# A change to a kernel

A Trainium2 kernel in raw Bass. Each change is traced through the code before it is run; then its result is given, and at the end why.

## The inputs

From the reference program:

~~~python
kernel_name = 'mk_decoder_postln_d1_seqx_r4_56c701'
~~~

The reference program's inputs, by name, type and shape:

~~~text
x: float32 [1, 2048, 256]
ctx_1024: float32 [1, 1601, 256]
L0_attn_Wq: float32 [64, 256]
L0_attn_Wk: float32 [64, 256]
L0_attn_Wv: float32 [64, 256]
L0_attn_Wo: float32 [256, 64]
L0_xattn_Wq: float32 [256, 1024]
L0_xattn_Wkv: float32 [256, 2048]
L0_xattn_Wout: float32 [1024, 256]
L0_xattn_bout: float32 [256]
L0_ffn_w1_w: float32 [1024, 256]
L0_ffn_w1_s: float32 [1024]
L0_ffn_w2_w: float32 [1024, 256]
L0_ffn_w2_s: float32 [1024]
L0_ffn_h1_w: float32 [1024, 1024]
L0_ffn_h1_s: float32 [1024]
L0_ffn_h2_w: float32 [1024, 1024]
L0_ffn_h2_s: float32 [1024]
L0_ffn_w3_w: float32 [256, 1024]
L0_ffn_w3_s: float32 [256]
~~~

## The kernel

This version passes the check below. Parts that the changes do not touch are left out, as marked.

~~~python
from contextlib import ExitStack
import concourse.bass as bass
from concourse import mybir
ALU = mybir.AluOpType
ACT = mybir.ActivationFunctionType
AX = mybir.AxisListType
F32 = mybir.dt.float32
F32R = mybir.dt.float32r
I32 = mybir.dt.int32
P = 128
S = 2048
SC = 1601
D = 256
DK = D // P
KH = 64
INNER = 1024
IK = INNER // P
F = 1024
FK = F // P
T = 512
CHUNKS = S // T
MEAN_TILE = -(-SC // P)
TT = T // P
LAST_CTX = MEAN_TILE + 1 - (CHUNKS - 1) * TT
LAST_KEYS = SC - (CHUNKS - 1) * T
assert 0 < LAST_CTX <= TT
EPS = 1e-5
DEN_EPS = 1e-6
W1, W2, H1, H2, W3 = 0, DK * F, 2 * DK * F, 2 * DK * F + FK * F, 2 * DK * F + 2 * FK * F
WCOLS = W3 + FK * D
EARLY = 2 * CHUNKS
ECOLS = H2 // EARLY
LATE = 10
LCOLS = (WCOLS - H2) // LATE
assert ECOLS * EARLY == H2 and LCOLS * LATE == WCOLS - H2
PIECES = EARLY + LATE
PAIRS = 3
GATE_SLOTS = FK
HID_SLOTS = FK // 2
OUT_SLOTS = TT // 2
SLOTS = GATE_SLOTS + 2 * HID_SLOTS + OUT_SLOTS
TILES = 3 * FK
HF = 3
LAST_PARTS = [(0, 2), (2, 3), (3, 4)]
STORES = CHUNKS - 1 + len(LAST_PARTS)
WARM_UP = 2
LO_PIECES = GATE_SLOTS + 2 * HID_SLOTS * 4 + OUT_SLOTS * 4
assert SLOTS % PAIRS == 0 and TILES % HF == 0 and LCOLS == F
def decoder_layer(nc, x_tok, x_feat, ctx_feat, wqkv_d, wo_d, wv_d, wout_d, bout_d, ffn_w, scales_d, w3s_d, out):
    with ExitStack() as ctx:
        def sem(name):
            return ctx.enter_context(nc.semaphore(name))
        def keep(name, shape, dt=F32):
            return ctx.enter_context(nc.sbuf_tensor(name, shape, dt))
        W = keep("W", [P, WCOLS], F32R)
# ... lines 56 to 70 left out
        def area(stack):
            return lambda name, shape, dt=F32: stack.enter_context(nc.sbuf_tensor(name, shape, dt))
# ... lines 73 to 84 left out
                wvo = sb("wvo", [P, DK, D])
# ... lines 86 to 122 left out
        ps = ctx.enter_context(nc.psum_tensor("ps", [P, 8, 512], F32))
        QK, KV, SC_B, ND_B, Y_B, U_B = 0, 1, 2, 3, 4, 6
# ... lines 125 to 138 left out
        got_scales, got_w3s = sem("got_scales"), sem("got_w3s")
        got_stage = [sem("got_stage0"), sem("got_stage1")]
        got_late = [sem("got_late0"), sem("got_late1")]
        got_again, stored = sem("got_again"), sem("stored")
        ident_zero, ident_made = sem("ident_zero"), sem("ident_made")
        mask_one, mask_made = sem("mask_one"), sem("mask_made")
        zeros_made, dve_consts = sem("zeros_made"), sem("dve_consts")
        wvo_done, qkv_done, sd_done, u_done = sem("wvo_done"), sem("qkv_done"), sem("sd_done"), sem("u_done")
        num_done, den_done, y_done, tr_done, flag_sum = sem("num_done"), sem("den_done"), sem("y_done"), sem("tr_done"), sem("flag_sum")
        wvo_copied, qkv_acted, u_copied = sem("wvo_copied"), sem("qkv_acted"), sem("u_copied")
        num_copied, x2T_copied, w_rounded = sem("num_copied"), sem("x2T_copied"), sem("w_rounded")
        x2_kept = sem("x2_kept")
        x1_made, x2_made, ctx_summed = sem("x1_made"), sem("x2_made"), sem("ctx_summed")
# ... lines 152 to 155 left out
        mv_made = [sem(f"mv{i}_made") for i in (1, 2, 3)]
        w_looked, weights_looked, flag_made = sem("w_looked"), sem("weights_looked"), sem("flag_made")
        ub_made = sem("ub_made")
        pool_consts, pool_step = sem("pool_consts"), sem("pool_step")
# ... lines 160 to 171 left out
        def _(sp):
            sp.dma_start(xT[:, 0, :], x_feat[0][:, 0, :]).then_inc(got_xT, 16)
            sp.dma_start(xT[:, 1:DK, :], x_feat[0][:, 1:DK, :]).then_inc(got_xT_rest, 16)
            for half in range(2):
                k = slice(half * IK // 2, (half + 1) * IK // 2)
                sp.dma_start(wv[:, k, :], wv_d[:, k, :]).then_inc(got_wv[half], 16)
                sp.dma_start(wout[:, k, :], wout_d[:, k, :]).then_inc(got_wout[half], 16)
            def load_piece(n, i):
                sp.dma_start(stage[i][:, :], ffn_w[:, bass.ds((2 * n + i) * ECOLS, ECOLS)]).then_inc(got_stage[i], 16)
            def load_xT(n):
                sp.wait_ge(qkv_done, n)
                sp.dma_start(xT[:, :, :], x_feat[bass.ds(n, 1)].rearrange("a p k t -> (a p) k t")).then_inc(got_xT, 16)
            def load_ctx(n, cols=T):
                sp.wait_ge(u_done, n)
                sp.wait_ge(ctx_summed, n)
                sp.dma_start(ctx_chunk[:, :, 0:cols], ctx_feat[:, :, bass.ds(n * T, cols)]).then_inc(got_ctx, 16)
            def keep_x2(n):
                sp.wait_ge(x2_made, n + 1)
                sp.dma_start(x2_all[:, bass.ds(n, 1), :].rearrange("p a c -> p (a c)"),
                             x2[:, :, :].rearrange("p t d -> p (t d)")).then_inc(x2_kept, 16)
            def chunk(n, ctx_cols=T, xT_left=True, first=False, last=False):
                if xT_left:
                    load_xT(n + 2)
                if not first:
                    sp.wait_ge(w_looked, 2 * n)
                    load_piece(n, 1)
                if not last:
                    load_ctx(n + 1, ctx_cols)
                    sp.wait_ge(res1_made, n + 1)
                    sp.dma_start(xt[:, :, :], x_tok[bass.ds(n + 1, 1)].rearrange("a p t d -> (a p) t d")).then_inc(got_xt, 16)
                    sp.wait_ge(w_looked, 2 * n + 1)
                    load_piece(n + 1, 0)
                if not first and not last:
                    keep_x2(n - 1)
            load_piece(0, 0)
            load_xT(1)
            load_piece(0, 1)
            chunk(0, first=True)
            with sp.Fori(1, CHUNKS - 2) as n:
                chunk(n)
            chunk(CHUNKS - 2, ctx_cols=LAST_KEYS, xT_left=False)
            chunk(CHUNKS - 1, xT_left=False, last=True)
            sp.wait_ge(res1_made, CHUNKS)
            for i in range(LATE):
                if i in (2, 4):
                    keep_x2(CHUNKS - 3 + i // 2)
                if i >= 2:
                    sp.wait_ge(w_looked, EARLY + i - 1)
                c = H2 + i * LCOLS
                sp.dma_start(late_stage[i % 2][:, :], ffn_w[:, c:c + LCOLS]).then_inc(got_late[i % 2], 16)
            def store(n, made, c0, c1):
                sp.wait_ge(out_made, made)
                sp.dma_start(out[bass.ds(n, 1), :, c0:c1].rearrange("a p c -> (a p) c"),
                             fin[:, c0 // D:c1 // D, :].rearrange("p t d -> p (t d)")).then_inc(stored, 16)
            def stores_of_last(made):
                for part, (t0, t1) in enumerate(LAST_PARTS):
                    store(CHUNKS - 1, made + part, t0 * D, t1 * D)
            with sp.Fori(0, CHUNKS - 1) as n:
                store(n, n + 1, 0, TT * D)
            stores_of_last(CHUNKS)
            gates = ffn_w[:, W1:H1].rearrange("p (k o) -> p k o", o=F)
            hidden = [ffn_w[:, h:h + FK * F].rearrange("p (k o) -> p k o", o=F) for h in (H1, H2)]
            def lo_pieces():
                for m in range(GATE_SLOTS):
                    yield gates[:, :, m * P:(m + 1) * P]
                for w in hidden:
                    for m in range(FK):
                        for k in (0, FK // 2):
                            yield w[:, k:k + FK // 2, m * P:(m + 1) * P]
                for _ in range(OUT_SLOTS):
                    for k in range(0, FK, 2):
                        yield ffn_w[:, W3 + k * D:W3 + (k + 2) * D]
            def load_again(n):
                for i, piece in enumerate(lo_pieces()):
                    if i or n is not CHUNKS:
                        sp.wait_ge(lo_made, LO_PIECES * (n - CHUNKS) + i)
                    dst = w_again[:, :]
                    if len(piece.shape) == 3:
                        dst = dst.rearrange("p (k o) -> p k o", o=P)
                    sp.dma_start(dst, piece).then_inc(got_again, 16)
                    if i == GATE_SLOTS + HID_SLOTS * 4 and n is not CHUNKS:
                        store(n - 1 - CHUNKS, n + STORES - CHUNKS, 0, TT * D)
            sp.wait_ge(flag_made, 1)
            finer = sp.value_load(flag[0:1, 0:1], min_val=0, max_val=1)
            with sp.If(finer > 0):
                sp.wait_ge(stored, 16 * STORES)
                load_again(CHUNKS)
# ... lines 259 to 265 left out
        def _(pool):
# ... lines 267 to 278 left out
            def factors(which, n, done, c0=0, c1=TT):
# ... lines 280 to 286 left out
                nc.gpsimd.tensor_tensor(rstd[which][:, cols], rstd[which][:, cols], minus_half[:, cols],
                                        ALU.pow).then_inc(norm_ready[which] if last else pool_step, 1)
                if not last:
                    pool.wait_ge(pool_step, done + 2)
                    nc.gpsimd.tensor_tensor(shift[which][:, cols], shift[which][:, cols], rstd[which][:, cols],
                                            ALU.mult).then_inc(norm_ready[which], 1)
            def add_bias(n):
                pool.wait_ge(u_copied, n + 1)
                nc.gpsimd.tensor_tensor(ub[:, :, :], ub[:, :, :], bout[:, :].unsqueeze(1).to_broadcast([P, TT, D]),
                                        ALU.add).then_inc(ub_made, 1)
            def both_factors(n):
                factors(0, n, 4 * n)
                factors(1, n, 4 * n + 2)
            pool.wait_ge(got_bout, 16)
            add_bias(0)
            with pool.Fori(1, CHUNKS) as n:
                both_factors(n - 1)
                add_bias(n)
            both_factors(CHUNKS - 1)
            def third_norms(done):
                with pool.Fori(0, CHUNKS - 1) as n:
                    factors(2, done + n, 4 * CHUNKS + done + n)
                for part, (t0, t1) in enumerate(LAST_PARTS):
                    n = done + CHUNKS - 1 + part
                    factors(2, n, 4 * CHUNKS + n, t0, t1)
            third_norms(0)
            pool.wait_ge(flag_made, 1)
            finer = pool.value_load(flag[0:1, 0:1], min_val=0, max_val=1)
            with pool.If(finer > 0):
                third_norms(STORES)
        @block.scalar
        def _(act):
# ... lines 319 to 325 left out
            act.dma_start(xt[:, :, :], x_tok[0]).then_inc(got_xt, 16)
            def qkv_parts(m, first=False):
                act.wait_ge(qkv_done, m + 1)
                nc.scalar.activation(e_qk[:, :], ps[:, QK, :], ACT.Exp)
                nc.scalar.activation(r_qk[:, :], ps[:, QK, :], ACT.Relu)
                nc.scalar.activation(e_k[:, :, :], kv_ps[:, :, 0:KH], ACT.Exp)
                nc.scalar.activation(r_k[:, :, :], kv_ps[:, :, 0:KH], ACT.Relu)
                if not first:
                    act.wait_ge(num_done, m)
                nc.scalar.copy(kv1[:, :, KH:2 * KH], kv_ps[:, :, KH:2 * KH]).then_inc(qkv_acted, 1)
            def round_piece(n, i):
                act.wait_ge(got_stage[i], 16 * (n + 1))
                nc.scalar.copy(W[:, bass.ds((2 * n + i) * ECOLS, ECOLS)], stage[i][:, :]).then_inc(w_rounded, 1)
            def round_late(i):
                act.wait_ge(got_late[i % 2], 16 * (i // 2 + 1))
                c = H2 + i * LCOLS
                nc.scalar.copy(W[:, c:c + LCOLS], late_stage[i % 2][:, :]).then_inc(w_rounded, 1)
            def first_norm(n):
                act.wait_ge(norm_ready[0], n + 1)
                for t in range(TT):
                    a = nc.scalar.activation(res1[:, t, :], res1[:, t, :], ACT.Identity, scale=rstd[0][:, t:t + 1],
                                             bias=shift[0][:, t:t + 1])
                a.then_inc(x1_made, 1)
            def second_norm(n, first=False):
                act.wait_ge(tr_done, n + 1)
                if not first:
                    act.wait_ge(x2_kept, 16 * n)
                act.wait_ge(norm_ready[1], n + 1)
                for t in range(TT):
                    a = nc.scalar.activation(x2[:, t, :], res2[:, t, :], ACT.Identity, scale=rstd[1][:, t:t + 1],
                                             bias=shift[1][:, t:t + 1])
                a.then_inc(x2_made, 1)
            def sum_ctx(n, keys=T, first=False):
                act.wait_ge(got_ctx, 16 * (n + 1))
                if not first:
                    act.wait_ge(ctx_summed, n)
                for k in range(DK):
                    a = nc.scalar.activation(ctx_again[:, k, 0:keys], ctx_chunk[:, k, 0:keys], ACT.Copy,
                                             accum_out=ctx_sums[:, k, bass.ds(n, 1)])
                a.then_inc(ctx_summed, 1)
            def keep_x2T(n):
                act.wait_ge(tr_done, n + 2)
                for k in range(DK):
                    c = nc.scalar.copy(x2T_all[:, k, bass.ds(n * T, T)], x2T_ps[k])
                c.then_inc(x2T_copied, 1)
            def chunk(n, step):
                last = step == CHUNKS - 1
                sum_ctx(n, LAST_KEYS if last else T, first=step == 0)
                if step >= 2 and not last:
                    second_norm(n - 2, first=step == 2)
                act.wait_ge(elu_made, n + 1)
                if not last:
                    qkv_parts(n + 1)
                act.wait_ge(num_done, n + 1)
                nc.scalar.copy(numT[:, :], numT_ps).then_inc(num_copied, 1)
                if last:
                    act.wait_ge(x2T_copied, 3)
                    split_x_hi(0)
                    second_norm(n - 2)
                if step >= 1:
                    first_norm(n - 1)
                if not last:
                    round_piece(n, 0)
                act.wait_ge(u_done, n + 1)
                if step >= 1:
                    act.wait_ge(res2_made, n)
                if not last:
                    nc.scalar.copy(ub[:, :, :], u_ps).then_inc(u_copied, 1)
                    round_piece(n, 1)
                else:
                    nc.scalar.copy(ub[:, 0:LAST_CTX, :], u_ps[:, 0:LAST_CTX, :])
                    mean_u = u_ps[:, LAST_CTX - 1, :].unsqueeze(1).to_broadcast([P, TT - LAST_CTX, D])
                    nc.scalar.copy(ub[:, LAST_CTX:TT, :], mean_u).then_inc(u_copied, 1)
                if step >= 2 and not last:
                    keep_x2T(n - 2)
            def split_x_hi(n):
                nc.scalar.copy(xs[0][:, :, :], x2T_all[:, :, bass.ds(n * T, T)]).then_inc(xs_hi_made, 1)
            qkv_parts(0, first=True)
            act.wait_ge(wvo_done, 1)
            for c in range(DK):
                cp = nc.scalar.copy(wvo[:, c, :], wvo_ps[c])
            cp.then_inc(wvo_copied, 1)
            chunk(0, 0)
            chunk(1, 1)
            with act.Fori(2, CHUNKS - 1) as n:
                chunk(n, 2)
            chunk(CHUNKS - 1, CHUNKS - 1)
            def hi(n, tile):
                h = h1 if tile // FK != 1 else h2
                nc.scalar.copy(h[0][:, tile % FK, :], hf[tile % HF][:, :]).then_inc(hi_made, 1)
            def ffn(n, base=0, first=False, last=False):
                for m in range(GATE_SLOTS + 1):
                    if m < GATE_SLOTS:
                        act.wait_ge(slot_done, SLOTS * n + m + 1)
                        if m >= HF:
                            act.wait_ge(h_ready, TILES * n + m - HF + 1)
                        nc.scalar.activation(hf[m % HF][:, :], ps[:, 2 * (m % PAIRS), :], ACT.Silu,
                                             scale=scales[:, m:m + 1]).then_inc(silu_made, 1)
                    if m:
                        act.wait_ge(gate_made, GATE_SLOTS * n + m)
                        hi(n, m - 1)
                    if first and m == 5:
                        round_piece(CHUNKS - 1, 0)
                    if first and m == GATE_SLOTS:
                        keep_x2T(CHUNKS - 3)
                        round_piece(CHUNKS - 1, 1)
                        second_norm(CHUNKS - 2)
                        first_norm(CHUNKS - 1)
                for layer in range(2):
                    if layer == 1 and not last:
                        act.wait_ge(slot_done, SLOTS * n + GATE_SLOTS)
                        split_x_hi(n + 1 - base)
                    for j in range(HID_SLOTS):
                        slot = GATE_SLOTS + layer * HID_SLOTS + j
                        act.wait_ge(slot_done, SLOTS * n + slot + 1)
                        for b in range(2):
                            tile = FK * (layer + 1) + 2 * j + b
                            act.wait_ge(h_ready, TILES * n + tile - HF + 1)
                            s = FK * (layer + 2) + 2 * j + b
                            nc.scalar.activation(hf[tile % HF][:, :], ps[:, 2 * (slot % PAIRS) + b, :], ACT.Gelu,
                                                 scale=scales[:, s:s + 1]).then_inc(gelu_made, 1)
                        if first and layer == 0 and j == 0:
                            act.wait_ge(res2_made, CHUNKS)
                        if first and layer == 0 and j == HID_SLOTS - 1:
                            act.wait_ge(x2_kept, 16 * CHUNKS)
                        for b in range(2):
                            tile = FK * (layer + 1) + 2 * j + b
                            act.wait_ge(gelu_made, 2 * FK * n + tile - FK + 1)
                            hi(n, tile)
                        if first and layer == 0 and j == 1:
                            second_norm(CHUNKS - 1)
                        if first and layer == 0:
                            round_late(2 * j)
                            round_late(2 * j + 1)
                            if j == 0:
                                keep_x2T(CHUNKS - 2)
                            if j == 2:
                                keep_x2T(CHUNKS - 1)
                        if first and layer == 1 and j < 2:
                            round_late(2 * HID_SLOTS + j)
            act.wait_ge(got_scales, 16)
            ffn(0, first=True)
            with act.Fori(1, CHUNKS - 1) as n:
                ffn(n)
            ffn(CHUNKS - 1, last=True)
            act.wait_ge(flag_made, 1)
            finer = act.value_load(flag[0:1, 0:1], min_val=0, max_val=1)
            with act.If(finer > 0):
                split_x_hi(0)
                with act.Fori(CHUNKS, 2 * CHUNKS - 1) as n:
                    ffn(n, base=CHUNKS)
                ffn(2 * CHUNKS - 1, base=CHUNKS, last=True)
        @block.vector
        def _(dve):
# ... lines 480 to 484 left out
            def elu(m):
                dve.wait_ge(qkv_acted, m + 1)
                nc.vector.scalar_tensor_tensor(qT[:, :], e_qk[0:KH, :], 1.0, r_qk[0:KH, :], ALU.min, ALU.add)
                nc.vector.scalar_tensor_tensor(kT[:, :], e_qk[KH:P, :], 1.0, r_qk[KH:P, :], ALU.min, ALU.add)
                nc.vector.scalar_tensor_tensor(kv1[:, :, 0:KH], e_k[:, :, :], 1.0, r_k[:, :, :],
                                               ALU.min, ALU.add).then_inc(elu_made, 1)
            def look(g, source, c, cols):
                dve.wait_ge(w_rounded, g + 1)
                nc.vector.scalar_tensor_tensor(source[:, :], source[:, :], 1.0, W[:, bass.ds(c, cols)].bitcast(F32),
                                               ALU.mult, ALU.not_equal,
                                               accum_out=unequal[:, bass.ds(g, 1)]).then_inc(w_looked, 1)
            def look_early(n, i):
                look(2 * n + i, stage[i], (2 * n + i) * ECOLS, ECOLS)
            def look_late(i):
                look(EARLY + i, late_stage[i % 2], H2 + i * LCOLS, LCOLS)
            def moments(which, n, src, tiles=range(TT)):
                for t in tiles:
                    s = nc.vector.bn_stats(stats[:, t, :], src[:, t, :])
                s.then_inc(stats_made[which], 1)
                dve.wait_ge(dve_consts, 1)
                dve.wait_ge(stats_made[which], n + 1)
                for t in tiles:
                    s = nc.vector.bn_aggr(mv[which][:, t, :], stats[:, t, :])
                s.then_inc(mv_made[which], 1)
            def scores(n, first=False):
                dve.wait_ge(sd_done, n + 1)
                nc.vector.tensor_tensor(sT[:, :, :], s_ps, mask[:, :, :], ALU.mult).then_inc(sT_made, 1)
                if not first:
                    dve.wait_ge(state_step, (TT + 1) * n)
                    nc.vector.tensor_copy(state[:, 0, :], state[:, TT, :]).then_inc(state_step, 1)
                else:
                    nc.vector.memset(state[:, 0, :], 0.0).then_inc(state_step, 1)
                for t in range(TT):
                    dve.wait_ge(state_step, (TT + 1) * n + t + 1)
                    nc.vector.tensor_tensor(state[:, t + 1, :], delta_ps[:, t, :], state[:, t, :],
                                            ALU.add).then_inc(state_step, 1)
            def fill_mean():
                dve.wait_ge(ctx_summed, CHUNKS)
                nc.vector.tensor_reduce(ctx_sum[:, :], ctx_sums[:, :, :], axis=AX.X, op=ALU.add).then_inc(mean_step, 1)
                dve.wait_ge(mean_step, 1)
                nc.vector.tensor_scalar(ctx_mean[:, :], ctx_sum[:, :], 1.0 / SC, None, ALU.mult).then_inc(mean_step, 1)
                dve.wait_ge(mean_step, 2)
                rows = LAST_CTX * P - LAST_KEYS
                for k in range(DK):
                    s = nc.vector.tensor_copy(ctx_chunk[:, k, LAST_KEYS:LAST_CTX * P],
                                              ctx_mean[:, k:k + 1].to_broadcast([P, rows]))
                s.then_inc(tail_filled, 1)
            def second_residual(n, first=False):
                dve.wait_ge(x1_made, n + 1)
                dve.wait_ge(ub_made, n + 1)
                if not first:
                    dve.wait_ge(x2_made, n)
                nc.vector.tensor_tensor(res2[:, :, :], res1[:, :, :], ub[:, :, :], ALU.add).then_inc(res2_made, 1)
            def second_moments(n):
                dve.wait_ge(res2_made, n + 1)
                moments(1, n, res2)
            def denominators(n, last=False):
                dve.wait_ge(den_done, n + 1)
                nc.vector.tensor_scalar(den[:, :], den_ps[last], DEN_EPS, None, ALU.add).then_inc(den_step, 1)
                dve.wait_ge(den_step, 2 * n + 1)
                nc.vector.reciprocal(rden[:, :], den[:, :]).then_inc(den_step, 1)
                dve.wait_ge(den_step, 2 * n + 2)
            def first_residual(n):
                dve.wait_ge(y_done, n + 1)
                dve.wait_ge(got_xt, 16 * (n + 1))
                for t in range(TT):
                    s = nc.vector.scalar_tensor_tensor(res1[:, t, :], y_ps[:, t, :], rden[:, t:t + 1], xt[:, t, :],
                                                       ALU.mult, ALU.add)
                s.then_inc(res1_made, 1)
            def first_moments(n):
                dve.wait_ge(res1_made, n + 1)
                moments(0, n, res1)
            def chunk(n, step):
                if step:
                    look_early(n - 1, 0)
                    first_moments(n - 1)
                    look_early(n - 1, 1)
                dve.wait_ge(num_done, n + 1)
                elu(n + 1)
                if step:
                    second_residual(n - 1, first=step == 1)
                scores(n + 1)
                denominators(n)
                if step:
                    second_moments(n - 1)
                first_residual(n)
            def last_chunk(n):
                first_moments(n - 1)
                fill_mean()
                split_x_lo(0, 0)
                denominators(n, last=True)
                look_early(n - 1, 0)
                second_residual(n - 1)
                dve.wait_ge(res2_made, CHUNKS - 1)
                first_residual(n)
                second_moments(n - 1)
            def split_x_lo(n, chunk_of_x):
                dve.wait_ge(xs_hi_made, n + 1)
                nc.vector.tensor_tensor(xs[1][:, :, :], x2T_all[:, :, bass.ds(chunk_of_x * T, T)],
                                        xs[0][:, :, :].bitcast(F32), ALU.subtract).then_inc(xs_ready, 1)
            elu(0)
            dve.wait_ge(mask_made, 1)
            scores(0, first=True)
            chunk(0, 0)
            chunk(1, 1)
            with dve.Fori(2, CHUNKS - 1) as n:
                chunk(n, 2)
            last_chunk(CHUNKS - 1)
            def lo(n, tile):
                h = h1 if tile // FK != 1 else h2
                dve.wait_ge(hi_made, TILES * n + tile + 1)
                nc.vector.tensor_tensor(h[1][:, tile % FK, :], hf[tile % HF][:, :],
                                        h[0][:, tile % FK, :].bitcast(F32), ALU.subtract).then_inc(h_ready, 1)
            gates_w = W[:, W1:H1].rearrange("p (k o) -> p k o", o=F)
            hidden_w = [W[:, h:h + FK * F].rearrange("p (k o) -> p k o", o=F) for h in (H1, H2)]
            def third_norm(n, count, t0, t1, step):
                tiles = range(t0, t1)
                if step == 0:
                    resid = x2_all[:, bass.ds(n, 1), t0 * D:t1 * D].rearrange("p a (t d) -> p (a t) d", d=D)
                    nc.vector.tensor_tensor(fin[:, t0:t1, :], fin[:, t0:t1, :], resid, ALU.add).then_inc(out_added, 1)
                    dve.wait_ge(out_added, count)
                    moments(2, count - 1, fin, tiles)
                else:
                    dve.wait_ge(norm_ready[2], count)
                    for t in tiles:
# ... lines 610 to 612 left out
            def ffn(n, finer=False, first=False, last=False):
                base, extra = (CHUNKS, STORES - CHUNKS) if finer else (0, 0)
                def weights_lo(i, hi_part):
                    dve.wait_ge(got_again, 16 * (LO_PIECES * (n - base) + i + 1))
                    if i:
                        dve.wait_ge(lo_used, LO_PIECES * (n - base) + i)
                    a, b = w_again[:, :], w_lo[:, :]
                    if len(hi_part.shape) == 3:
                        a, b = (v.rearrange("p (k o) -> p k o", o=P) for v in (a, b))
                    nc.vector.tensor_tensor(b, a, hi_part.bitcast(F32), ALU.subtract).then_inc(lo_made, 1)
                for m in range(GATE_SLOTS + 1):
# ... lines 624 to 627 left out
                        nc.vector.scalar_tensor_tensor(hf[m % HF][:, :], ps[:, 2 * (m % PAIRS) + 1, :],
                                                       scales[:, FK + m:FK + m + 1], hf[m % HF][:, :],
                                                       ALU.mult, ALU.mult).then_inc(gate_made, 1)
                    if m:
                        lo(n, m - 1)
                    if first and not finer and m == 1:
                        look_early(CHUNKS - 2, 1)
                if first and not finer:
                    first_moments(CHUNKS - 1)
                    look_early(CHUNKS - 1, 0)
                    look_early(CHUNKS - 1, 1)
                    second_residual(CHUNKS - 1)
                    second_moments(CHUNKS - 1)
                i = GATE_SLOTS
                for layer in range(2):
                    if layer == 1 and not last:
                        split_x_lo(n + 1, n + 1 - base)
                    for j in range(HID_SLOTS):
# ... lines 646 to 658 left out
                        if not first and layer == 0 and j < 2:
                            third_norm(n - 1 - base, n + extra, 0, TT, step=j)
                def take_output(part, t0, t1):
                    if part == 0 and not (first and not finer):
# ... lines 663 to 666 left out
                    if whole:
                        dve.wait_ge(slot_done, SLOTS * n + slot + 1)
                    else:
                        dve.wait_ge(tile_done, n + 1)
                    nc.vector.tensor_tensor(fin[:, t0:t1, :], ps[:, bank:bank + t1 - t0, 0:D],
                                            w3s[:, :].unsqueeze(1).to_broadcast([P, t1 - t0, D]),
                                            ALU.mult).then_inc(out_read if whole else tile_read, 1)
                    if last and whole:
                        dve.wait_ge(out_read, OUT_SLOTS * n + t0 // 2 + 1)
                    elif last:
                        dve.wait_ge(tile_read, n // CHUNKS + 1)
                    if last:
                        third_norm(n - base, n + extra + part + 1, t0, t1, step=0)
                for part, (t0, t1) in enumerate(LAST_PARTS if last else ((0, 2), (2, 4))):
                    if finer and t0 % 2 == 0:
# ... lines 682 to 689 left out
            ffn(0, first=True)
            dve.wait_ge(w_looked, PIECES)
            nc.vector.tensor_reduce(unequal_sum[:, :], unequal[:, :], axis=AX.X, op=ALU.add).then_inc(weights_looked, 1)
            with dve.Fori(1, CHUNKS - 1) as n:
                ffn(n)
            dve.wait_ge(flag_sum, 1)
            nc.vector.tensor_scalar(flag[:, :], flag_ps, 0.0, None, ALU.is_gt).then_inc(flag_made, 1)
            ffn(CHUNKS - 1, last=True)
            dve.wait_ge(flag_made, 1)
            finer = dve.value_load(flag[0:1, 0:1], min_val=0, max_val=1)
            with dve.If(finer > 0):
                split_x_lo(CHUNKS, 0)
                ffn(CHUNKS, finer=True, first=True)
                with dve.Fori(CHUNKS + 1, 2 * CHUNKS - 1) as n:
                    ffn(n, finer=True)
                ffn(2 * CHUNKS - 1, finer=True, last=True)
        @block.tensor
        def _(pe):
            def qkv(m, first=False):
                pe.wait_ge(got_xT, 16 * (m + 1))
                for k in range(DK):
                    if first and k == 1:
                        pe.wait_ge(got_xT_rest, 16)
                    nc.tensor.matmul(ps[:, QK, :], wqkv[:, k, 0:2 * KH], xT[:, k, :], start=(k == 0), stop=(k == DK - 1))
                for t in range(TT):
                    for k in range(DK):
                        mm = nc.tensor.matmul(kv_ps[:, t, :], xT[:, k, t * P:(t + 1) * P], wqkv[:, k, KH:3 * KH],
                                              start=(k == 0), stop=(k == DK - 1))
                mm.then_inc(qkv_done, 1)
            def transposes(n):
                pe.wait_ge(x2_made, n + 1)
                for k in range(DK):
                    for t in range(TT):
                        mm = nc.tensor.transpose(x2T_ps[k][:, t * P:(t + 1) * P], x2[:, t, k * P:(k + 1) * P], ident[:, :])
                mm.then_inc(tr_done, 1)
            def scores(n, first=False):
                pe.wait_ge(elu_made, n + 1)
                if not first:
                    pe.wait_ge(num_copied, n)
                for t in range(TT):
                    nc.tensor.matmul(s_ps[:, t, :], kT[:, t * P:(t + 1) * P], qT[:, t * P:(t + 1) * P], start=True, stop=True)
                for t in range(TT):
                    mm = nc.tensor.matmul(delta_ps[:, t, :], kv1[:, t, 0:KH], kv1[:, t, KH:2 * KH + 1], start=True, stop=True)
                mm.then_inc(sd_done, 1)
            def cross_attention(n, step):
                pe.wait_ge(got_ctx, 16 * (n + 1))
                if step == CHUNKS - 1:
                    pe.wait_ge(tail_filled, 1)
                if step:
                    pe.wait_ge(u_copied, n)
                    pe.wait_ge(x2T_copied, n)
                for t in range(LAST_CTX if step == CHUNKS - 1 else TT):
                    for k in range(DK):
                        mm = nc.tensor.matmul(u_ps[:, t, :], ctx_chunk[:, k, t * P:(t + 1) * P], wvo[:, k, :],
                                              start=(k == 0), stop=(k == DK - 1))
                mm.then_inc(u_done, 1)
            def chunk(n, step):
                last = step == CHUNKS - 1
                if step and not last:
                    pe.wait_ge(den_step, 2 * n - 1)
                if not last:
                    qkv(n + 1)
                pe.wait_ge(sT_made, n + 1)
                pe.wait_ge(state_step, (TT + 1) * (n + 1))
                for t in range(TT):
                    cols = slice(t * P, (t + 1) * P)
                    nc.tensor.matmul(numT_ps[:, cols], kv1[:, t, KH:2 * KH + 1], sT[:, t, :], start=True, stop=False)
                    mm = nc.tensor.matmul(numT_ps[:, cols], state[:, t, :], qT[:, cols], start=False, stop=True)
                mm.then_inc(num_done, 1)
                if not last:
                    cross_attention(n, step)
                if not last:
                    scores(n + 1)
                pe.wait_ge(num_copied, n + 1)
                for t in range(TT):
                    cols = slice(t * P, (t + 1) * P)
                    mm = nc.tensor.matmul(den_ps[last][:, t:t + 1], numT[:, cols], den_pick[:, :], start=True, stop=True)
                mm.then_inc(den_done, 1)
                if step:
                    pe.wait_ge(res1_made, n)
                for t in range(TT):
                    cols = slice(t * P, (t + 1) * P)
                    mm = nc.tensor.matmul(y_ps[:, t, :], numT[0:KH, cols], wo[:, :], start=True, stop=True)
                mm.then_inc(y_done, 1)
                if last:
                    cross_attention(n, step)
                if step >= 2 and not last:
                    pe.wait_ge(u_copied, n + 1)
                    transposes(n - 2)
            pe.sem_inc(tr_done, 1)
            pe.wait_ge(zeros_made, 1)
            for _ in range(WARM_UP):
                nc.tensor.matmul(ps[:, U_B, :], sT[:, 0, :], sT[:, :, :].rearrange("p t c -> p (t c)"), start=True, stop=True)
            pe.wait_ge(got_wqkv, 16)
            qkv(0, first=True)
            for half in range(2):
                pe.wait_ge(got_wv[half], 16)
# ... lines 787 to 791 left out
            mm.then_inc(wvo_done, 1)
            pe.wait_ge(dve_consts, 1)
            scores(0, first=True)
            pe.wait_ge(wvo_copied, 1)
            pe.wait_ge(ident_made, 1)
            pe.wait_ge(got_wo, 16)
            chunk(0, 0)
            chunk(1, 1)
            with pe.Fori(2, CHUNKS - 1) as n:
                chunk(n, 2)
            chunk(CHUNKS - 1, CHUNKS - 1)
            def ffn(n, finer=False, first=False):
                def bank(slot, b):
                    return ps[:, 2 * (slot % PAIRS) + b, :]
                def pair_free(slot):
                    if slot == 0:
                        pass
# ... lines 809 to 814 left out
                    elif slot < PAIRS + GATE_SLOTS:
                        pe.wait_ge(gate_made, GATE_SLOTS * n + slot - PAIRS + 1)
                    else:
                        pe.wait_ge(gelu_made, 2 * FK * n + 2 * (slot - PAIRS - GATE_SLOTS + 1))
                def weights_in(pieces):
                    if first:
                        pe.wait_ge(w_rounded, pieces)
                piece = LO_PIECES * (n - CHUNKS)
                pe.wait_ge(xs_ready, n + 1)
                weights_in(-(-H1 // ECOLS))
                for m in range(GATE_SLOTS):
                    pair_free(m)
                    if finer:
                        pe.wait_ge(lo_made, piece + 1)
                        piece += 1
                        for b in range(2):
                            for k in range(DK):
                                c = (DK * b + k) * P
                                for part in range(2):
                                    mm = nc.tensor.matmul(bank(m, b), w_lo[:, c:c + P], xs[part][:, k, :],
                                                          start=(k == 0 and part == 0), stop=False)
                        mm.then_inc(lo_used, 1)
                    for b, w in enumerate((W1, W2)):
# ... lines 838 to 912 left out
            pe.wait_ge(weights_looked, 1)
            nc.tensor.matmul(flag_ps, unequal_sum[:, :], ones[:, :], start=True, stop=True).then_inc(flag_sum, 1)
            ffn(CHUNKS - 1)
            pe.wait_ge(flag_made, 1)
# ... lines 917 to 920 left out
_IN = ["x_tok", "x_feat", "ctx_feat", "wqkv", "wo", "wv", "wout", "bout", "ffn_w", "scales", "w3s"]
def kernel(x, ctx_1024, L0_attn_Wq, L0_attn_Wk, L0_attn_Wv, L0_attn_Wo, L0_xattn_Wq, L0_xattn_Wkv, L0_xattn_Wout,
# ... lines 923 to 927 left out
    def features_on_partitions(a):
        a = np.asarray(a)
        return a.reshape(-1, P, a.shape[1]).transpose(1, 0, 2)
# ... lines 931 to 948 left out
    args = [nc.dram_tensor("in_" + name, arrays[name].shape, mybir.dt.from_np(arrays[name].dtype), kind="ExternalInput").ap() for name in _IN]
    out = nc.dram_tensor("layer_out", (CHUNKS, P, TT * D), F32, kind="ExternalOutput").ap()
# ... lines 951 to 955 left out
~~~

## The check

Each version is built for the chip and then run in the instruction-level simulator with its race detector on. The run must end, and the outputs must be finite and agree with the reference within bounds. A version can fail by a data race, a semaphore race, a deadlock, NaN or inf, wrong values, a read of memory that it has not written, or a refusal by the build. The simulator fills memory that was never written with NaN and refuses most reads of bytes that still belong to an earlier tile.

## Change 1, to the kernel above

~~~diff
--- before.py
+++ after.py
@@ -28,7 +28,7 @@
 DEN_EPS = 1e-6
 W1, W2, H1, H2, W3 = 0, DK * F, 2 * DK * F, 2 * DK * F + FK * F, 2 * DK * F + 2 * FK * F
 WCOLS = W3 + FK * D
-EARLY = 2 * CHUNKS
+EARLY = CHUNKS + 4
 ECOLS = H2 // EARLY
 LATE = 10
 LCOLS = (WCOLS - H2) // LATE
@@ -176,8 +176,8 @@
                 k = slice(half * IK // 2, (half + 1) * IK // 2)
                 sp.dma_start(wv[:, k, :], wv_d[:, k, :]).then_inc(got_wv[half], 16)
                 sp.dma_start(wout[:, k, :], wout_d[:, k, :]).then_inc(got_wout[half], 16)
-            def load_piece(n, i):
-                sp.dma_start(stage[i][:, :], ffn_w[:, bass.ds((2 * n + i) * ECOLS, ECOLS)]).then_inc(got_stage[i], 16)
+            def load_piece(g, i):
+                sp.dma_start(stage[i][:, :], ffn_w[:, bass.ds(g * ECOLS, ECOLS)]).then_inc(got_stage[i], 16)
             def load_xT(n):
                 sp.wait_ge(qkv_done, n)
                 sp.dma_start(xT[:, :, :], x_feat[bass.ds(n, 1)].rearrange("a p k t -> (a p) k t")).then_inc(got_xT, 16)
@@ -189,29 +189,30 @@
                 sp.wait_ge(x2_made, n + 1)
                 sp.dma_start(x2_all[:, bass.ds(n, 1), :].rearrange("p a c -> p (a c)"),
                              x2[:, :, :].rearrange("p t d -> p (t d)")).then_inc(x2_kept, 16)
-            def chunk(n, ctx_cols=T, xT_left=True, first=False, last=False):
+            def chunk(n, stage_in=1, ctx_cols=T, xT_left=True, first=False, last=False):
                 if xT_left:
                     load_xT(n + 2)
-                if not first:
-                    sp.wait_ge(w_looked, 2 * n)
-                    load_piece(n, 1)
                 if not last:
                     load_ctx(n + 1, ctx_cols)
                     sp.wait_ge(res1_made, n + 1)
                     sp.dma_start(xt[:, :, :], x_tok[bass.ds(n + 1, 1)].rearrange("a p t d -> (a p) t d")).then_inc(got_xt, 16)
-                    sp.wait_ge(w_looked, 2 * n + 1)
-                    load_piece(n + 1, 0)
+                    sp.wait_ge(w_looked, n + 4)
+                    load_piece(n + 5, stage_in)
                 if not first and not last:
                     keep_x2(n - 1)
             load_piece(0, 0)
+            load_piece(1, 1)
             load_xT(1)
-            load_piece(0, 1)
+            for g in range(2, 5):
+                sp.wait_ge(w_looked, g - 1)
+                load_piece(g, g % 2)
             chunk(0, first=True)
-            with sp.Fori(1, CHUNKS - 2) as n:
-                chunk(n)
-            chunk(CHUNKS - 2, ctx_cols=LAST_KEYS, xT_left=False)
+            for n in range(1, CHUNKS - 2):
+                chunk(n, stage_in=(n + 5) % 2)
+            chunk(CHUNKS - 2, stage_in=(CHUNKS + 3) % 2, ctx_cols=LAST_KEYS, xT_left=False)
             chunk(CHUNKS - 1, xT_left=False, last=True)
             sp.wait_ge(res1_made, CHUNKS)
+            sp.wait_ge(u_done, CHUNKS)
             for i in range(LATE):
                 if i in (2, 4):
                     keep_x2(CHUNKS - 3 + i // 2)
@@ -333,9 +334,11 @@
                 if not first:
                     act.wait_ge(num_done, m)
                 nc.scalar.copy(kv1[:, :, KH:2 * KH], kv_ps[:, :, KH:2 * KH]).then_inc(qkv_acted, 1)
-            def round_piece(n, i):
-                act.wait_ge(got_stage[i], 16 * (n + 1))
-                nc.scalar.copy(W[:, bass.ds((2 * n + i) * ECOLS, ECOLS)], stage[i][:, :]).then_inc(w_rounded, 1)
+            def round_piece(g, i, turn):
+                act.wait_ge(got_stage[i], 16 * (turn + 1))
+                nc.scalar.copy(W[:, bass.ds(g * ECOLS, ECOLS)], stage[i][:, :]).then_inc(w_rounded, 1)
+            def round_early(g):
+                round_piece(g, g % 2, g // 2)
             def round_late(i):
                 act.wait_ge(got_late[i % 2], 16 * (i // 2 + 1))
                 c = H2 + i * LCOLS
@@ -368,11 +371,11 @@
                 for k in range(DK):
                     c = nc.scalar.copy(x2T_all[:, k, bass.ds(n * T, T)], x2T_ps[k])
                 c.then_inc(x2T_copied, 1)
-            def chunk(n, step):
-                last = step == CHUNKS - 1
-                sum_ctx(n, LAST_KEYS if last else T, first=step == 0)
-                if step >= 2 and not last:
-                    second_norm(n - 2, first=step == 2)
+            def chunk(n):
+                last = n == CHUNKS - 1
+                sum_ctx(n, LAST_KEYS if last else T, first=n == 0)
+                if n >= 2 and not last:
+                    second_norm(n - 2, first=n == 2)
                 act.wait_ge(elu_made, n + 1)
                 if not last:
                     qkv_parts(n + 1)
@@ -382,34 +385,34 @@
                     act.wait_ge(x2T_copied, 3)
                     split_x_hi(0)
                     second_norm(n - 2)
-                if step >= 1:
+                if n >= 1:
                     first_norm(n - 1)
-                if not last:
-                    round_piece(n, 0)
+                round_early(n + 4 if n else 3)
                 act.wait_ge(u_done, n + 1)
-                if step >= 1:
+                if n >= 1:
                     act.wait_ge(res2_made, n)
                 if not last:
                     nc.scalar.copy(ub[:, :, :], u_ps).then_inc(u_copied, 1)
-                    round_piece(n, 1)
                 else:
                     nc.scalar.copy(ub[:, 0:LAST_CTX, :], u_ps[:, 0:LAST_CTX, :])
                     mean_u = u_ps[:, LAST_CTX - 1, :].unsqueeze(1).to_broadcast([P, TT - LAST_CTX, D])
                     nc.scalar.copy(ub[:, LAST_CTX:TT, :], mean_u).then_inc(u_copied, 1)
-                if step >= 2 and not last:
+                if n == 0:
+                    round_early(4)
+                if n >= 2 and not last:
                     keep_x2T(n - 2)
             def split_x_hi(n):
                 nc.scalar.copy(xs[0][:, :, :], x2T_all[:, :, bass.ds(n * T, T)]).then_inc(xs_hi_made, 1)
             qkv_parts(0, first=True)
+            round_early(0)
+            round_early(1)
             act.wait_ge(wvo_done, 1)
             for c in range(DK):
                 cp = nc.scalar.copy(wvo[:, c, :], wvo_ps[c])
             cp.then_inc(wvo_copied, 1)
-            chunk(0, 0)
-            chunk(1, 1)
-            with act.Fori(2, CHUNKS - 1) as n:
-                chunk(n, 2)
-            chunk(CHUNKS - 1, CHUNKS - 1)
+            round_early(2)
+            for n in range(CHUNKS):
+                chunk(n)
             def hi(n, tile):
                 h = h1 if tile // FK != 1 else h2
                 nc.scalar.copy(h[0][:, tile % FK, :], hf[tile % HF][:, :]).then_inc(hi_made, 1)
@@ -424,11 +427,8 @@
                     if m:
                         act.wait_ge(gate_made, GATE_SLOTS * n + m)
                         hi(n, m - 1)
-                    if first and m == 5:
-                        round_piece(CHUNKS - 1, 0)
                     if first and m == GATE_SLOTS:
                         keep_x2T(CHUNKS - 3)
-                        round_piece(CHUNKS - 1, 1)
                         second_norm(CHUNKS - 2)
                         first_norm(CHUNKS - 1)
                 for layer in range(2):
@@ -493,8 +493,8 @@
                 nc.vector.scalar_tensor_tensor(source[:, :], source[:, :], 1.0, W[:, bass.ds(c, cols)].bitcast(F32),
                                                ALU.mult, ALU.not_equal,
                                                accum_out=unequal[:, bass.ds(g, 1)]).then_inc(w_looked, 1)
-            def look_early(n, i):
-                look(2 * n + i, stage[i], (2 * n + i) * ECOLS, ECOLS)
+            def look_early(g):
+                look(g, stage[g % 2], g * ECOLS, ECOLS)
             def look_late(i):
                 look(EARLY + i, late_stage[i % 2], H2 + i * LCOLS, LCOLS)
             def moments(which, n, src, tiles=range(TT)):
@@ -554,18 +554,19 @@
             def first_moments(n):
                 dve.wait_ge(res1_made, n + 1)
                 moments(0, n, res1)
-            def chunk(n, step):
-                if step:
-                    look_early(n - 1, 0)
+            def chunk(n):
+                if n:
+                    look_early(n + 3)
                     first_moments(n - 1)
-                    look_early(n - 1, 1)
                 dve.wait_ge(num_done, n + 1)
                 elu(n + 1)
-                if step:
-                    second_residual(n - 1, first=step == 1)
+                if n == 0:
+                    look_early(3)
+                if n:
+                    second_residual(n - 1, first=n == 1)
                 scores(n + 1)
                 denominators(n)
-                if step:
+                if n:
                     second_moments(n - 1)
                 first_residual(n)
             def last_chunk(n):
@@ -573,7 +574,7 @@
                 fill_mean()
                 split_x_lo(0, 0)
                 denominators(n, last=True)
-                look_early(n - 1, 0)
+                look_early(CHUNKS + 2)
                 second_residual(n - 1)
                 dve.wait_ge(res2_made, CHUNKS - 1)
                 first_residual(n)
@@ -584,11 +585,12 @@
                                         xs[0][:, :, :].bitcast(F32), ALU.subtract).then_inc(xs_ready, 1)
             elu(0)
             dve.wait_ge(mask_made, 1)
+            look_early(0)
+            look_early(1)
             scores(0, first=True)
-            chunk(0, 0)
-            chunk(1, 1)
-            with dve.Fori(2, CHUNKS - 1) as n:
-                chunk(n, 2)
+            look_early(2)
+            for n in range(CHUNKS - 1):
+                chunk(n)
             last_chunk(CHUNKS - 1)
             def lo(n, tile):
                 h = h1 if tile // FK != 1 else h2
@@ -631,11 +633,9 @@
                     if m:
                         lo(n, m - 1)
                     if first and not finer and m == 1:
-                        look_early(CHUNKS - 2, 1)
+                        look_early(CHUNKS + 3)
                 if first and not finer:
                     first_moments(CHUNKS - 1)
-                    look_early(CHUNKS - 1, 0)
-                    look_early(CHUNKS - 1, 1)
                     second_residual(CHUNKS - 1)
                     second_moments(CHUNKS - 1)
                 i = GATE_SLOTS
@@ -731,21 +731,21 @@
                 for t in range(TT):
                     mm = nc.tensor.matmul(delta_ps[:, t, :], kv1[:, t, 0:KH], kv1[:, t, KH:2 * KH + 1], start=True, stop=True)
                 mm.then_inc(sd_done, 1)
-            def cross_attention(n, step):
+            def cross_attention(n):
                 pe.wait_ge(got_ctx, 16 * (n + 1))
-                if step == CHUNKS - 1:
+                if n == CHUNKS - 1:
                     pe.wait_ge(tail_filled, 1)
-                if step:
+                if n:
                     pe.wait_ge(u_copied, n)
                     pe.wait_ge(x2T_copied, n)
-                for t in range(LAST_CTX if step == CHUNKS - 1 else TT):
+                for t in range(LAST_CTX if n == CHUNKS - 1 else TT):
                     for k in range(DK):
                         mm = nc.tensor.matmul(u_ps[:, t, :], ctx_chunk[:, k, t * P:(t + 1) * P], wvo[:, k, :],
                                               start=(k == 0), stop=(k == DK - 1))
                 mm.then_inc(u_done, 1)
-            def chunk(n, step):
-                last = step == CHUNKS - 1
-                if step and not last:
+            def chunk(n):
+                last = n == CHUNKS - 1
+                if n and not last:
                     pe.wait_ge(den_step, 2 * n - 1)
                 if not last:
                     qkv(n + 1)
@@ -757,7 +757,7 @@
                     mm = nc.tensor.matmul(numT_ps[:, cols], state[:, t, :], qT[:, cols], start=False, stop=True)
                 mm.then_inc(num_done, 1)
                 if not last:
-                    cross_attention(n, step)
+                    cross_attention(n)
                 if not last:
                     scores(n + 1)
                 pe.wait_ge(num_copied, n + 1)
@@ -765,15 +765,15 @@
                     cols = slice(t * P, (t + 1) * P)
                     mm = nc.tensor.matmul(den_ps[last][:, t:t + 1], numT[:, cols], den_pick[:, :], start=True, stop=True)
                 mm.then_inc(den_done, 1)
-                if step:
+                if n:
                     pe.wait_ge(res1_made, n)
                 for t in range(TT):
                     cols = slice(t * P, (t + 1) * P)
                     mm = nc.tensor.matmul(y_ps[:, t, :], numT[0:KH, cols], wo[:, :], start=True, stop=True)
                 mm.then_inc(y_done, 1)
                 if last:
-                    cross_attention(n, step)
-                if step >= 2 and not last:
+                    cross_attention(n)
+                if n >= 2 and not last:
                     pe.wait_ge(u_copied, n + 1)
                     transposes(n - 2)
             pe.sem_inc(tr_done, 1)
@@ -795,11 +795,8 @@
             pe.wait_ge(wvo_copied, 1)
             pe.wait_ge(ident_made, 1)
             pe.wait_ge(got_wo, 16)
-            chunk(0, 0)
-            chunk(1, 1)
-            with pe.Fori(2, CHUNKS - 1) as n:
-                chunk(n, 2)
-            chunk(CHUNKS - 1, CHUNKS - 1)
+            for n in range(CHUNKS):
+                chunk(n)
             def ffn(n, finer=False, first=False):
                 def bank(slot, b):
                     return ps[:, 2 * (slot % PAIRS) + b, :]
~~~

### Trace

1. Hunks in order.
   - `EARLY` becomes `CHUNKS + 4`.
   - SP: `load_piece(g, i)` takes a piece number. Prologue loads of pieces 0 to 4 are new, and `chunk(n)` loads piece n+5. The Fori becomes a Python range, and a `u_done` wait is added before the late loads.
   - ACT: `round_piece(g, i, turn)` and `round_early(g)` replace the old form. Pieces 0, 1, 2 are rounded before chunk 0, 3 and 4 in chunk 0, and 5, 6, 7 in chunks 1 to 3. The two roundings in `ffn` are gone.
   - DVE: `look_early(g)`, with looks 0 to 2 before chunk 0, 3 to 5 in the chunks, 6 in `last_chunk` and 7 in `ffn`.
   - PE: `step` is removed and the loops are unrolled.
   - Touched: `stage`, `late_stage`, `W`, `unequal`, `got_stage`, `w_rounded`, `w_looked`.

2. Constants. `CHUNKS` = 2048/512 = 4, so `EARLY` is 8 as before. H2 = 4096 + 8192 = 12288 and `ECOLS` = 1536, so the assert holds. `PIECES` stays 18 and the late look index `EARLY + i` is unchanged. No buffer grows.

3. Does each piece land in the stage that is read? The SP issues 0→stage0, 1→1, 2→0, 3→1, 4→0. Then `chunk(0)` uses the default `stage_in=1` for piece 5. `chunk(1)` gives (1+5)%2 = 0 for piece 6, and `chunk(2)` gives (4+3)%2 = 1 for piece 7. ACT uses `g % 2`, as does DVE. The parities agree for all eight.

4. Do the DMA counts match? Stage0 gets pieces 0, 2, 4, 6, counting 16, 32, 48, 64. `round_early` waits for `16 * (g // 2 + 1)`, the same numbers. Stage1 is alike for 1, 3, 5, 7. The Trainium skill's DMA page warns that two DMAs in flight on one semaphore can meet each other's waits. Piece 2 waits for `w_looked` 1, 3 for 2, 4 for 3, 5 for 4, 6 for 5 and 7 for 6. Each value is the look of the stage's previous tenant, which follows `w_rounded`, which follows that tenant's full DMA count. One DMA per stage is in flight, and the overwrite is ordered after both readers and after the in-place write of `look`.

5. Do increments follow piece order? ACT rounds 0, 1, 2, then 3 and 4 in chunk 0, then `n + 4` = 5, 6, 7. DVE looks at 0, 1, 2, 3, then `n + 3` = 4, 5, then `CHUNKS + 2` = 6, then `CHUNKS + 3` = 7. `look` waits for `g + 1`, so every look follows its own rounding. All eight early columns of `unequal` are written once. Late rounding starts in `ffn`, after piece 7, so `w_rounded` still means a prefix.

6. Can the prologue block? SP issues `load_xT(1)` before waiting for any look. ACT does `qkv_parts(0)`, then rounds 0 and 1 from unconditional loads. DVE does `elu(0)`, looks 0 and 1, then `scores(0)`. PE reaches `wvo_done` from `wv` and `wout`, which SP issued first, then `scores(0)`. Round 2 needs `w_looked` 1, which look 0 gives. Look 2 needs round 2, which follows `wvo_done`. SP then loads piece 4. Nothing in this ring needs a transfer of SP's `chunk(0)`.

7. Chunk 0. ACT round 3 needs piece 3, released by `w_looked` 2. DVE look 3 comes after `elu(1)`, and ACT's `qkv_parts(1)` needs `num_done` 1, which needs only `scores(0)` on DVE. ACT then waits for `u_done` 1. PE runs `cross_attention(0)` before `scores(1)`, so that arrives. Round 4 needs piece 4, released by look 2, which is earlier on DVE. Closed.

8. Chunk 1. DVE look 4 needs `w_rounded` 5, the tail of ACT chunk 0. `first_norm(0)` needs the moments behind that look; they arrive through the Pool. Round 5 needs piece 5, for which SP needs `res1_made` 1 and `w_looked` 4, both from DVE chunk 0. SP's `load_ctx(1)` needs `u_done` 1 and `ctx_summed` 1, both met. ACT then waits for `res2_made` 1, which DVE makes after `elu(2)`, fed by ACT's earlier `qkv_parts(2)`.

9. Chunk 2. DVE look 5 needs round 5 from ACT chunk 1. Round 6 needs piece 6: `res1_made` 2 at the end of DVE chunk 1 and `w_looked` 5 inside it. SP's `keep_x2(0)` needs `x2_made` 1, which ACT makes at the start of chunk 2, after `got_ctx` 48, and SP issued that transfer before `keep_x2(0)`. No ring.

10. Chunk 3. Round 7 needs piece 7: `res1_made` 3 from DVE chunk 2 and `w_looked` 6 from look 5. SP meets `keep_x2(1)` only after issuing piece 7. DVE look 6 needs `w_rounded` 7, done in ACT chunk 2. The wait `x2T_copied >= 3` keeps the same count: only `keep_x2T(0)` has run in either version, and any initial increments are in omitted, unchanged lines. `res2_made` 3 needs `x1_made` 3, which precedes round 7. Look 7 in DVE's `ffn` waits for 8, already on its way.

11. Late loads. Before, SP waited for `w_looked` 6, made in DVE's `ffn` at m = 1; that gate is gone. Could `late_stage` share bytes with attention buffers? The allocation is left out, though `area` suggests reuse. What is last read there: `xt` by `first_residual(3)`, covered by `res1_made` 4. `numT`, `wo`, `kv1`, `sT` and `qT` are ahead of `y_done` 4, covered by the same. `ctx_chunk` and `wvo` are read by `cross_attention(3)` after `y_done`, hence possibly still in use at `res1_made` 4; `sp.wait_ge(u_done, CHUNKS)` covers these. `ctx_again` and the mean tiles precede `tail_filled`, hence `u_done` 4. `bout` is read by `add_bias(3)` later, but the old gate at m = 1 did not imply `ub_made` 4 either.

12. Could early rounding hit live bytes? Writes of pieces 0 and 1 into `W` now precede `wvo_done`. `W` is its own `keep` allocation, so it shares no bytes with `wv` or `wout` unless an omitted view says so. `stage` was already filled in the prologue before the change, so its bytes are not shared with the prologue's inputs.

13. Unrolling. `bass.ds` with Python integers was already used by the old `chunk(0, 0)`. `first=n == 2` in `second_norm` skips the same wait as the old step 2; for n = 3, `x2_kept` 16 is waited for. PE's `n` tests equal the old `step` tests. The late loop's `w_looked` 9 is look_late(0), unchanged. PE's `weights_in` counts are met no later than before.

14. No fault appears in the counts, parities or waits. The riskiest new access is the late DMA into `late_stage`, now issued before DVE's feed-forward part starts; `sp.wait_ge(u_done, CHUNKS)` together with `res1_made` closes it as far as the printed lines show. The remaining doubt is the omitted allocation. The forecast is a pass.

Verdict before the run: it passes the check (chance of passing: 87 in 100).

### Result

The version passed the check.

## Why change 1 passed

A near version failed with a data race:

~~~text
RaceCondition: Single-core race (core 0)
WRITE(late_stage1) without proper synchronization with prior op READ(wvo) which is PE instruction #189, but this WRITE is only synchronized with PE instructions through #186. The current op is SDMA packets on HWDGE queue of SP (qSPDynamicHW) engines 0,1,2,3,4,5,6,7,8,9,10,11,12,13,14,15 (#26 on engine 0).
Prior Instruction I-3570 :  PE Matmult out=[dt.float32@ps_set+3328:[[4096, 128], [1, 256]]] in=[dt.float32@wvo_set:[[512, 128], [1, 256]], dt.float32@ctx_chunk_set+128:[[1024, 128], [1, 128]]] start_tensor_calc=True stop_tensor_calc=False tile_size=(128, 128) tile_position=(0, 0) 
[cut]
~~~

From that version to this one (the hunks that bear on the fault; 11 others are left out):

~~~diff
--- before.py
+++ after.py
@@ -213,4 +213,5 @@
             chunk(CHUNKS - 1, xT_left=False, last=True)
             sp.wait_ge(res1_made, CHUNKS)
+            sp.wait_ge(u_done, CHUNKS)
             for i in range(LATE):
                 if i in (2, 4):
~~~

The version passed the simulator; the chip is not run. The weakest place is the first pair of late loads, `i` = 0 and 1, which have no `w_looked` wait. The near version had only `sp.wait_ge(res1_made, CHUNKS)` before them. Its message names a write of `late_stage1` against PE #189 reading `wvo`, with ordering only through #186. The output offset 3328 is 6·512 + 256, and the `ctx_chunk` offset is 128, so this is `t` = 1, `k` = 0. `LAST_CTX` is 2, and the read belongs to `cross_attention(3)`, which PE issues after `y_done`. `res1_made` 4 follows `y_done` 4 but not those matmuls; #186 is likely the last `y_ps` matmul.

The added `sp.wait_ge(u_done, CHUNKS)` waits for the increment on the last matmul of that block. The 11 other hunks between the two versions are not printed; the message points at none of them.

The kernel before the change had no such line. There SP waited for `w_looked` 6 before the last early load. That look stood in DVE's `ffn` at `m == 1`, behind `lo(n, 0)`, hence behind ACT's first Silu and a PE slot issued after `cross_attention(3)`. The change moved that look earlier. The rule, from code and message: a DMA into bytes that another engine's compute last read needs a wait that shows that read complete, directly or through other engines.

The trace in hindsight. The forecast was right. Step 11 decided it: it saw that the old gate was gone, named `wvo` and `ctx_chunk` as still in use at `res1_made` 4, and closed both with the `u_done` wait. The near run confirms the reuse of `wvo` bytes by `late_stage1`, which step 11 only suspected because the allocation is left out.

Step 1 is false in one place: "Prologue loads of pieces 0 to 4 are new". The old prologue already loaded pieces 0 and 1, as `load_piece(0, 0)` and `load_piece(0, 1)`; only 2, 3 and 4 are new there.

Step 12 also rested on left-out allocation lines. The pass settles its doubt about early writes to `W`, and the ring checks of steps 6 to 10, for the simulator.

To carry over. When a change moves work earlier and so weakens a semaphore gate, list the reads that the old gate covered indirectly, and check that each buffer reloaded over those bytes still waits for the last of them.
